# A change to a kernel

A Trainium2 kernel in raw Bass for eight cores. Each change is traced through the code before it is run; then its result is given, and at the end why.

## The inputs

From the reference program:

~~~python
kernel_name = 'mk_macaron_d1_jaxref_2048_daf3ff'
def setup_inputs(seed: int = 0):
    np.random.seed(seed)
    _w = jnp.asarray
    def _L0_attn_setup():
        import jax, jax.numpy as jnp
        import numpy as np
        HIDDEN = 2048
        NUM_HEADS = 16
        HEAD_DIM = 128
        BLOCK_SIZE = 64
        NUM_ACTIVE_BLOCKS = 4
        NEG_INF = -1e+30
        def _block_diagonal_additive_mask(seq_len: int) -> jnp.ndarray:
            bandwidth = NUM_ACTIVE_BLOCKS // 2
            bid = jnp.arange(seq_len) // BLOCK_SIZE
            active = jnp.abs(bid[:, None] - bid[None, :]) <= bandwidth
            return jnp.where(active, 0.0, NEG_INF).astype(jnp.float32)
        key = jax.random.key(seed)
        k0, k1, k2, k3, k4 = jax.random.split(key, 5)
        B, S = (2, 2048)
        scale = 1.0 / np.sqrt(HIDDEN)
        return {'hidden_states': jax.random.normal(k0, (B, S, HIDDEN), dtype=jnp.float32), 'Wq': jax.random.normal(k1, (HIDDEN, NUM_HEADS * HEAD_DIM), dtype=jnp.float32) * scale, 'Wk': jax.random.normal(k2, (HIDDEN, NUM_HEADS * HEAD_DIM), dtype=jnp.float32) * scale, 'Wv': jax.random.normal(k3, (HIDDEN, NUM_HEADS * HEAD_DIM), dtype=jnp.float32) * scale, 'Wo': jax.random.normal(k4, (NUM_HEADS * HEAD_DIM, HIDDEN), dtype=jnp.float32) * scale}
    _L0_attn_in = _L0_attn_setup()
    def _L0_ffn_setup():
        import jax, jax.numpy as jnp
        import numpy as np
        B, S, D, K, R = (4, 2048, 2048, 8, 64)
        key = jax.random.key(seed)
        ks = jax.random.split(key, 7)
        x = jax.random.normal(ks[0], (B, S, D), dtype=jnp.float32)
        U = jax.random.normal(ks[1], (K, D, R), dtype=jnp.float32) * 0.02
        V = jax.random.normal(ks[2], (K, R, D), dtype=jnp.float32) * 0.02
        W1 = jax.random.normal(ks[3], (D, D), dtype=jnp.float32) * 0.02
        b1 = jnp.zeros((D,), dtype=jnp.float32)
        W2 = jax.random.normal(ks[4], (D, K), dtype=jnp.float32) * 0.02
        b2 = jnp.zeros((K,), dtype=jnp.float32)
        return {'x': x, 'U': U, 'V': V, 'W1': W1, 'b1': b1, 'W2': W2, 'b2': b2}
    _L0_ffn_in = _L0_ffn_setup()
    _d = {
        "L0_attn_hidden_states": _L0_attn_in["hidden_states"],
        "L0_attn_Wq": _L0_attn_in["Wq"],
        "L0_attn_Wk": _L0_attn_in["Wk"],
        "L0_attn_Wv": _L0_attn_in["Wv"],
        "L0_attn_Wo": _L0_attn_in["Wo"],
        "L0_ffn_U": _L0_ffn_in["U"],
        "L0_ffn_V": _L0_ffn_in["V"],
        "L0_ffn_W1": _L0_ffn_in["W1"],
        "L0_ffn_b1": _L0_ffn_in["b1"],
        "L0_ffn_W2": _L0_ffn_in["W2"],
        "L0_ffn_b2": _L0_ffn_in["b2"],
    }
    _x0 = _d["L0_attn_hidden_states"]
    _d["L0_attn_hidden_states"] = jax.random.normal(jax.random.fold_in(jax.random.key(seed), 1), (4, 4096, 2048), dtype=_x0.dtype)
    del _x0
    return _d
~~~

## The kernel

This version passes the check below. Parts that the changes do not touch are left out, as marked.

~~~python
from collections import deque
from contextlib import ExitStack
import numpy as np
import ml_dtypes
import concourse.bass as bass
import concourse.mybir as mybir
from concourse.bass_utils import run_bass_kernel_spmd
F32 = mybir.dt.float32
BF16 = mybir.dt.bfloat16
AF = mybir.ActivationFunctionType
ALU = mybir.AluOpType
AX = mybir.AxisListType
BF = ml_dtypes.bfloat16
D = 2048
NT = 17
NQ = 16
NEG = -1.0e30
EPS = 1e-5
QSCALE = float(128 ** -0.5)
GROUPS = [(0, 3), (3, 2), (5, 3), (8, 3), (11, 3), (14, 3)]
QGROUPS = [(0, 3), (3, 2), (5, 3), (8, 3), (11, 3), (14, 2)]
NG = 6
GROUP_OF = {t: g for g, (a, n) in enumerate(GROUPS) for t in range(a, a + n)}
PAIRS = 8
# ... lines 25 to 28 left out
        self.h, self.name, self.n, self.at, self.known = h, name, 0, {}, known
    def mark(self, key, by=1):
        self.n += by
        self.at[key] = self.n
        return self.h, by
# ... lines 34 to 37 left out
class Waiter:
    def __init__(self, e):
        self.e, self.seen = e, {}
    def wait_ge(self, sig, key):
        v = sig.of(key)
        if self.seen.get(sig.name, 0) < v:
            self.seen[sig.name] = v
            self.e.wait_ge(sig.h, v)
    def own(self, sig):
        if self.seen.get(sig.name, 0) < sig.n:
            self.seen[sig.name] = sig.n
            self.e.wait_ge(sig.h, sig.n)
def tiles(L, g):
    a, n = (GROUPS if L == "a" else QGROUPS)[g]
    return range(a, a + n)
def schedule():
    steps = []
    go = steps.append
# ... lines 56 to 61 left out
    tb = {"n": 0, "first": {}}
    hs = {"a": 0, "c": 0}
# ... lines 64 to 70 stand in the diff
    soft_at = [None]
    def load_x(t, w1=None):
# ... lines 73 to 89 stand in the diff
        hs[L] += 1
        go(("w1", L, g, e, i, before))
        logits(L)
        go(("relu", L, g, e, i, s))
        lg_late[L] = (g, e, s)
    def logits(L):
        if lg_late[L] is not None:
            g, e, s = lg_late[L]
            lg_late[L] = None
            go(("logits", L, g, e, s, soft_at[0]))
# ... lines 100 to 103 left out
    def vu(L, g, filler):
        ts = list(tiles(L, g))
        n = len(ts)
        held = []
        def z(t, i):
            s = zs[L]
            zs[L] += 1
            go(("z", L, g, t, i, s))
            return s
        def zturn(t, s):
            k = zts[L]
            zts[L] += 1
            go(("zturn", L, g, t, s, tb["n"], k))
            tb["n"] += 1
            return k
        for t in range(n):
            i, before = r(("dve_z", (L, g, t)))
            go(("v", L, g, t, i, before))
            if t == 0 and (L, g) not in soft:
                logits(L)
                softmax(L, g)
            held.append(z(t, i) if t < 2 else i)
        zT = [zturn(0, held[0])]
        if n == 3:
            held[2] = z(2, held[2])
        filler()
        for t in range(1, n):
            zT.append(zturn(t, held[t]))
        for t in range(n):
            for cg in range(4):
                i, before = r(("dve_u", (L, ts[t], cg)))
                go(("u", L, g, ts[t], cg, zT[t], i, before))
# ... lines 136 to 246 stand in the diff
    bank["at"] %= 4
    tb["first"]["attention"] = tb["n"]
# ... lines 249 to 260 left out
    for pr in range(PAIRS):
        for g in range(NG):
            work = [("k", 0), ("k", 1), ("q", 0), ("q", 1)]
            work += [("v", k) for k in range(GROUPS[g][1])]
            for n, (kind, k) in enumerate(work):
# ... lines 266 to 277 stand in the diff
                    elif pr == PAIRS - 1:
                        go(("load_wo", 0))
# ... lines 280 to 294 left out
    def wo(t, cg):
        i, before = r(("dve_x2", (t, cg)))
# ... lines 297 to 302 left out
    for cg in range(4):
# ... lines 304 to 314 left out
        for cg in range(4):
# ... lines 316 to 333 left out
    for cg in range(4):
# ... lines 335 to 342 left out
    where = {4: 0, 5: 1, 0: 0, 1: 1, 2: 0, 3: 1}
    def load_x2(t):
# ... lines 345 to 377 stand in the diff
                softmax("c", 4)
# ... lines 379 to 401 stand in the diff
                f()
        if g + 1 < 4:
            vu("c", g, lambda: w1("c", g + 1, 0))
        else:
            vu("c", g, lambda: logits("c"))
    return steps, xslot, where, tb["first"], units[0]
def emit(known):
# ... lines 409 to 421 stand in the diff
    didb = nc.dram_tensor("d_idb", [128, 128], BF16, kind="ExternalInput")
# ... lines 423 to 429 stand in the diff
    def at(name, off, cols, dt):
        return nc.alloc_sbuf_tensor_at(name, [128, cols], dt, offset=base + off)
# ... lines 432 to 434 left out
    def S(name):
        if name not in sigs:
            sigs[name] = Signal(ctx.enter_context(nc.semaphore(name)), name, known)
        return sigs[name]
    def view(t, off, *dims):
        return bass.AP(t, off, [[t.ap().ap[0][0], 128], *[list(d) for d in dims]])
# ... lines 441 to 450 stand in the diff
    xoff = [0, 12288, 20480, 32768, 45056, 57344]
    xn2T = [at(f"xn2T{g}", xoff[g], 16 * 128 * GROUPS[g][1], BF16) for g in range(NG)]
# ... lines 453 to 456 left out
    wS = {(n, s): at(f"w{n}S{s}", slab[s] + 8192 * j, 4096, BF16)
# ... lines 458 to 463 left out
    Wo = [at(f"Wo{s}", woff[s], 8192, BF16) for s in range(4)]
# ... lines 465 to 467 left out
    W1c = [at(f"W1c{s}", o, 8192, BF16) for s, o in enumerate((73728, 122880, 0, 16384))]
    Vc = at("Vc", 147456, 8192, BF16)
    Uc = at("Uc", 32768, 8192, BF16)
# ... lines 471 to 485 left out
    lnb = [tiny(f"lnb{s}", 24 * 3, F32) for s in range(2)]
    mvb = [tiny(f"mvb{s}", 6, F32) for s in range(2)]
    sdb = [tiny(f"sdb{s}", 9, F32) for s in range(2)]
# ... lines 489 to 499 left out
    V = {"a": Va, "c": Vc}
    U = {"a": Ua, "c": Uc}
    xnT = {"a": xnTa, "c": xnTc}
    xnb = {"a": xna, "c": xnc}
    hT = {"a": hTa, "c": hTc}
    zt = {"a": zta, "c": ztc}
    zTb = {"a": zTa, "c": zTc}
    def xbuf(L, t):
# ... lines 508 to 523 stand in the diff
    last_unit = {}
    unit_of = {}
    for st in steps:
# ... lines 527 to 529 left out
    last_v = {"a": {}, "c": {}}
    for st in steps:
        if st[0] == "v":
            last_v[st[1]][st[2]] = (st[1], st[2], st[3])
    soft_order = {L: [st[2] for st in steps if st[0] == "softmax" and st[1] == L] for L in "ac"}
    def o_stores(t):
# ... lines 536 to 541 stand in the diff
        sp = Waiter(e)
        for st in steps:
            kind = st[0]
            if kind == "load_x":
                _, t, s, before, w1 = st
                if before is not None:
                    sp.wait_ge(S("dve_xn"), ("ln2", before))
                    if before < NQ:
                        sp.wait_ge(S(f"x1_stored{s}"), before)
                if w1 is not None:
                    sp.wait_ge(S("w1_loaded_a" + ("lo0" if w1 == 0 else "lo1")), w1)
                e.dma_start(Xa[s][:, :], dx[t * 128:(t + 1) * 128, :]).then_inc(
                    *S(f"x_loaded{s}").mark(t, 16))
            elif kind == "store" and st[1] == "a":
                t = st[2]
                if t < NQ:
                    sp.wait_ge(S("dve_u"), ("a", t, 3))
                    s = xslot[("a", t)]
# ... lines 560 to 579 stand in the diff
                if u >= NP:
                    sp.wait_ge(S("pe_o"), u - NP)
# ... lines 582 to 584 left out
            elif kind == "store_o":
                _, u, pr, t = st
                sp.wait_ge(S("dve_o"), u)
                e.dma_start(od[t * 128:(t + 1) * 128, pr * 256:(pr + 1) * 256],
                            ost[u % 4][:, :]).then_inc(*S(f"o_stored{u % 4}").mark(u, 16))
            elif kind == "load_x2" or kind == "load_x1" and st[1] >= 5:
                _, t, s, before = st
                if before[0] == "proj":
                    sp.wait_ge(S("pe_proj"), before[1:])
# ... lines 594 to 628 left out
            elif kind == "store":
                t = st[2]
                s = xslot[("c", t)]
                sp.wait_ge(S("dve_u"), ("c", t, 3))
                e.dma_start(dy[t * 128:(t + 1) * 128, :], Xc[s][:, :]).then_inc(
                    *S(f"y_stored{s}").mark(t, 16))
        for t in range(NQ):
            sp.wait_ge(S(f"y_stored{xslot[('c', t)]}"), t)
    def gpsimd(e):
        gp = Waiter(e)
        for st in steps:
            kind = st[0]
# ... lines 641 to 678 stand in the diff
                gp.wait_ge(S(f"x1_stored{xslot[('a', t)]}"), t)
                e.dma_start(Xc[s][:, :], x1d[t * 128:(t + 1) * 128, :]).then_inc(
                    *S(f"x1_early{t}").mark(t, 16))
            elif kind == "load_wo":
# ... lines 683 to 689 stand in the diff
                if s == 0:
                    gp.wait_ge(S("pe_o"), n_units - 1)
                    for name, u in o_stores(NQ - 1):
# ... lines 693 to 705 stand in the diff
        def turn_bank(n):
            if n == tb_first["last"] or n == tb_first["last"] + 1:
                pe.wait_ge(S("act_p"), (n_units - 1, 1))
            elif n >= 2:
                pe.wait_ge(S("act_turned"), ("n", n - 2))
            pe.wait_ge(S("const_idb"), 0)
# ... lines 712 to 721 stand in the diff
                                         (n % 2) * 1024 + (j + 1) * 128],
                                      b[:, c * 128:(c + 1) * 128], idb[:, :])
                ins.then_inc(*S("pe_turned").mark(n))
                S("pe_turned").at[("xn", L, xn, half)] = S("pe_turned").n
            elif kind == "w1":
                _, L, g, e1, i, before = st
                w = len(tiles(L, g)) * 128
                if L == "a" and e1 < 4 and e1 % 4 >= 2:
                    pe.wait_ge(S("w1_loaded_ahi0"), 0)
                else:
# ... lines 732 to 738 stand in the diff
                                   W1[L][e1 // 4][:, c * 512 + (e1 % 4) * 128:
                                                  c * 512 + (e1 % 4 + 1) * 128],
                                   src[:, c * w:(c + 1) * w], start=(c == 0), stop=(c == 15))
                ins.then_inc(*S("pe_w1").mark((L, g, e1)))
            elif kind == "logits":
                _, L, g, e1, s, softmax_before = st
# ... lines 745 to 779 left out
            elif kind == "u":
                _, L, g, t, cg, k, i, before = st
                pe.wait_ge(S(f"u_loaded_{L}"), 0)
                pe.wait_ge(S("act_turned"), ("z", L, k))
# ... lines 784 to 788 left out
                ins.then_inc(*S("pe_u").mark((L, t, cg)))
                S("pe_u").at[("zT", L, k)] = S("pe_u").n
            elif kind == "proj":
                _, pk, pr, g, k, i, before = st
                s = pr % 2
                a, n = GROUPS[g] if pk != "q" else QGROUPS[g]
# ... lines 795 to 801 stand in the diff
                    if pk == "v":
# ... lines 803 to 811 left out
                ins.then_inc(*S("pe_proj").mark((pk, pr, g, k)))
                S("pe_proj").at[(pr, g)] = S("pe_proj").n
            elif kind == "scores":
                _, u, pr, t = st
# ... lines 816 to 851 left out
            elif kind == "wo":
                _, t, cg, i, before = st
# ... lines 854 to 856 left out
                pe.wait_ge(S(f"wo_loaded{cg}"), cg)
# ... lines 858 to 864 left out
                ins.then_inc(*S("pe_wo").mark((t, cg)))
    def vector(e):
        dve = Waiter(e)
# ... lines 868 to 904 stand in the diff
                n = len(tiles(L, g))
# ... lines 906 to 908 left out
                ch = S("dve_soft")
# ... lines 910 to 915 left out
                e.tensor_add(three(lgb), three(pL, col), view(B2b, 0, (0, n), (1, 8))).then_inc(
                    *S("dve_logits").mark((L, g)))
                dve.own(S("dve_logits"))
                e.tensor_reduce(m, three(lgb), AX.X, ALU.max).then_inc(*ch.mark("at"))
# ... lines 920 to 923 left out
                e.tensor_reduce(s, three(exb), AX.X, ALU.add).then_inc(*ch.mark("at"))
                dve.own(ch)
                e.reciprocal(r, s).then_inc(*ch.mark("at"))
                dve.own(ch)
                e.scalar_tensor_tensor(three(al), three(exb), 0.5, wide(8), ALU.mult,
                                       ALU.mult).then_inc(*ch.mark((L, g)))
            elif kind == "z":
                _, L, g, t, i, s = st
                dve.wait_ge(S("pe_v"), (L, g, t))
# ... lines 933 to 940 stand in the diff
                    *S("dve_z").mark((L, g, t)))
            elif kind == "u":
                _, L, g, t, cg, k, i, before = st
                dve.wait_ge(S("pe_u"), (L, t, cg))
# ... lines 945 to 951 stand in the diff
                    lo = h * 512 + (320 if half == 0 else 0)
                    e.memset(pS[64 * half:64 * half + 64, lo:lo + 64], NEG).then_inc(
# ... lines 954 to 956 left out
            elif kind == "proj" and st[1] == "q":
                _, pk, pr, g, k, i, before = st
                a, n = QGROUPS[g]
# ... lines 960 to 965 stand in the diff
                _, u, pr, t = st
# ... lines 967 to 969 left out
                e.reduce_max(a[:, 0:2], view(pS, c0, (512, 2), (1, w)), AX.X, negate=True).then_inc(
                    *S("dve_max").mark(u))
            elif kind == "values":
                _, u, pr, t = st
                a = att[u % 8]
                dve.wait_ge(S("act_p"), (u, 1))
                e.reciprocal(a[:, 4:6], a[:, 2:4]).then_inc(*S("dve_rs").mark(u))
# ... lines 977 to 983 left out
            elif kind == "wo":
                _, t, cg, i, before = st
                s = x2_slot[t]
                xs = Xc[s][:, cg * 512:(cg + 1) * 512]
                if t < 5:
                    dve.wait_ge(S(f"x1_early{t}"), t)
                else:
                    dve.wait_ge(S(f"xc_loaded{s}"), ("load_x1", t))
                dve.wait_ge(S("pe_wo"), (t, cg))
                e.tensor_add(xs, xs, R[i][:, :]).then_inc(*S("dve_x2").mark((t, cg)))
    def scalar(e):
        act = Waiter(e)
        for name, dst, src in (("b1", b1T, db1), ("b2", B2b, db2), ("idb", idb, didb)):
            e.dma_start(dst[:, :], src[:, :]).then_inc(*S("const_" + name).mark(0, 16))
# ... lines 998 to 1022 stand in the diff
            elif kind == "relu":
                _, L, g, e1, i, s = st
                w = len(tiles(L, g)) * 128
                act.wait_ge(S("pe_w1"), (L, g, e1))
# ... lines 1027 to 1031 left out
            elif kind == "softmax":
                _, L, g = st
# ... lines 1034 to 1037 left out
            elif kind == "zturn":
                _, L, g, t, s, n, k = st
                act.wait_ge(S("pe_turned"), n)
                if k >= 3:
                    act.wait_ge(S("pe_u"), ("zT", L, k - 3))
                e.copy(zTb[L][k % 3][:, :], pT[:, (n % 2) * 1024: (n % 2) * 1024 + 512]).then_inc(
                    *S("act_turned").mark(("n", n)))
                S("act_turned").at[("z", L, k)] = S("act_turned").n
            elif kind == "proj" and st[1] != "q":
                _, pk, pr, g, k, i, before = st
                a, n = GROUPS[g]
                w = n * 128
# ... lines 1050 to 1059 stand in the diff
                else:
                    t = a + k
                    e.copy(Vb[pr % 2][:, t * 256:(t + 1) * 256], R[i][:, 0:256]).then_inc(
                        *S("act_kv").mark((pk, pr, g, k)))
            elif kind == "scores":
                _, u, pr, t = st
# ... lines 1066 to 1077 left out
    x2_again = set()
    for st in steps:
# ... lines 1080 to 1084 left out
    for st in steps:
# ... lines 1086 to 1097 left out
    return emit(known)[0]
def _host_inputs(L0_attn_hidden_states, L0_attn_Wq, L0_attn_Wk, L0_attn_Wv,
# ... lines 1100 to 1114 stand in the diff
    b1t = np.ascontiguousarray(np.asarray(L0_ffn_b1, np.float32).reshape(16, 128).T)
    b2b = np.ascontiguousarray(
# ... lines 1117 to 1121 left out
    for core in range(8):
        b, half = core // 2, core % 2
# ... lines 1124 to 1137 left out
        b, half = core // 2, core % 2
# ... lines 1139 to 1141 left out
~~~

## The check

Each version is built for the chip and then run in the instruction-level simulator with its race detector on. The run must end, and the outputs must be finite and agree with the reference within bounds. A version can fail by a data race, a semaphore race, a deadlock, NaN or inf, wrong values, a read of memory that it has not written, or a refusal by the build. The simulator fills memory that was never written with NaN and refuses most reads of bytes that still belong to an earlier tile.

## Change 1, to the kernel above

~~~diff
--- before.py
+++ after.py
@@ -64,7 +64,7 @@
     zs = {"a": 0, "c": 0}
     zts = {"a": 0, "c": 0}
     xn = {"a": 0, "c": 0}
-    xs = deque((s, None) for s in range(7))
+    xs = deque((s, None) for s in range(8))
     xslot = {}
     lg_late = {"a": None, "c": None}
     soft = set()
@@ -73,17 +73,39 @@
         s, before = xs.popleft()
         xslot[("a", t)] = s
         go(("load_x", t, s, before, w1))
-    def ln_stats(k, L, ts, use):
-        go(("ln_stats", k, L, tuple(ts), use))
-    def ln_apply(k, L, i, t, use):
+    norms = [0]
+    held_norm = {}
+    def ln_stats(L, t, use):
+        k = norms[0] % 2
+        norms[0] += 1
+        held_norm[(use, t)] = k
+        go(("ln_stats", k, L, t, use))
+    def ln_apply(L, t, use):
         n = xn[L]
         xn[L] = n + 1
-        go(("ln_apply", k, L, i, t, use, n))
+        go(("ln_apply", held_norm[(use, t)], L, t, use, n))
+        if use == "ln2":
+            go(("store_xn2", t, n))
+            xs.append((xslot[("a", t)], t))
         return n
-    def ln_turn(L, n, dst, g, w, i, t, use):
+    def pe_turn(L, g, t, n, use):
+        ts = list(tiles(L, g))
         for half in range(2):
-            go(("ln_turn", L, n, half, dst, g, w, i, t, use, tb["n"]))
+            go(("ln_turn", L, n, half, g, len(ts), ts.index(t), t, use, tb["n"]))
             tb["n"] += 1
+    def dma_turn(L, g, t, n, use):
+        ts = list(tiles(L, g))
+        go(("dma_turn", L, n, g, len(ts), ts.index(t), t, use))
+    def norm_steps(L, ts, use, then=lambda t, n: None):
+        ts = list(ts)
+        out = [lambda: ln_stats(L, ts[0], use)]
+        for i, t in enumerate(ts):
+            def step(i=i, t=t):
+                if i + 1 < len(ts):
+                    ln_stats(L, ts[i + 1], use)
+                then(t, ln_apply(L, t, use))
+            out.append(step)
+        return out
     def w1(L, g, e):
         i, before = r(("act_h", (L, g, e)))
         s = hs[L]
@@ -136,111 +158,69 @@
             go(("store", L, ts[t]))
             if L == "c":
                 xc_free.append((xslot[("c", ts[t])], "y", ts[t]))
-    def ln2_do(g, i):
-        t = GROUPS[g][0] + i
-        n = ln_apply(1, "a", i, t, "ln2")
-        xs.append((xslot[("a", t)], t))
-        return n
-    def ln2_part(g):
-        n = GROUPS[g][1]
-        kept = {}
-        def begin():
-            ln_stats(1, "a", tiles("a", g), "ln2")
-            for i in range(min(2, n)):
-                kept[i] = ln2_do(g, i)
-        def one(i):
-            def run():
-                ln_turn("a", kept[i], "xn2s", g, n, i, GROUPS[g][0] + i, "ln2")
-                if i == n - 1:
-                    go(("store_xn2", g))
-                if i == 0 and n == 3:
-                    kept[2] = ln2_do(g, 2)
-            return run
-        return begin, [one(i) for i in range(n)]
-    def ln1_part(g):
-        n = GROUPS[g][1]
-        a = GROUPS[g][0]
-        kept = {}
-        def begin():
-            ln_stats(0, "a", tiles("a", g), "ln1")
-            for i in range(min(2, n)):
-                kept[i] = ln_apply(0, "a", i, a + i, "ln1")
-        def one(i):
-            def run():
-                ln_turn("a", kept[i], "xnT", g, n, i, a + i, "ln1")
-                if i == 0 and n == 3:
-                    kept[2] = ln_apply(0, "a", 2, a + 2, "ln1")
-            return run
-        return begin, [one(i) for i in range(n)]
     for t in range(3):
         load_x(t)
     go(("weights_a",))
-    for t in range(3, 7):
+    for t in range(3, 8):
         load_x(t, 0 if t < 5 else 1)
-    for i, t in enumerate(tiles("a", 0)):
-        ln_stats(i % 2, "a", [t], "ln1")
-        n = ln_apply(i % 2, "a", 0, t, "ln1")
-        ln_turn("a", n, "xnT", 0, 3, i, t, "ln1")
-    b1, t1 = ln1_part(1)
+    for t in tiles("a", 0):
+        ln_stats("a", t, "ln1")
+        pe_turn("a", 0, t, ln_apply("a", t, "ln1"), "ln1")
+    first = norm_steps("a", tiles("a", 1), "ln1", lambda t, n: turn1.append((t, n)))
+    turn1 = []
+    third = norm_steps("a", tiles("a", 2), "ln1", lambda t, n: dma_turn("a", 2, t, n, "ln1"))
     for s in range(4):
         for e in range(4 * s, 4 * s + 4):
             w1("a", 0, e)
-            if e == 0:
-                b1()
-            if e in (2, 3):
-                t1[e - 2]()
+            if s == 0 and e < 3:
+                first[e]()
+            if s == 0 and e >= 2:
+                t, n = turn1[e - 2]
+                pe_turn("a", 1, t, n, "ln1")
         for e in range(4 * s, 4 * s + 4):
             w1("a", 1, e)
             if e == 12:
                 softmax("a", 0)
-    vu("a", 0, lambda: None)
-    logits("a")
+            if s == 2:
+                third[e - 8]()
+    vu("a", 0, lambda: logits("a"))
     softmax("a", 1)
-    begin, turns = ln2_part(0)
-    begin()
-    for f in turns:
-        f()
-    load_x(7)
-    begin1, turns1 = ln1_part(2)
-    begin1()
     vu("a", 1, lambda: None)
-    for f in turns1:
-        f()
     w1("a", 2, 0)
     for g in range(2, NG):
         hooks = {}
-        b2, t2 = ln2_part(g - 1)
-        hooks[0] = [b2]
-        for i, f in enumerate(t2):
-            hooks.setdefault(5 + i, []).append(f)
+        def hook(e, f):
+            hooks.setdefault(e, []).append(f)
+        before = list(range(0, 5)) if g == 2 else list(tiles("a", g - 1))
+        for i, f in enumerate(norm_steps("a", before, "ln2")):
+            hook(i + 1, f)
         if g + 1 < NG:
-            b1, t1 = ln1_part(g + 1)
             def more_x(g=g):
                 for t in tiles("a", g + 1):
                     if ("a", t) not in xslot:
                         load_x(t)
-            hooks.setdefault(7, []).append(more_x)
-            hooks.setdefault(8, []).append(b1)
-            for i, f in enumerate(t1):
-                hooks.setdefault(12 + i, []).append(f)
+            hook(len(before) + 1, more_x)
+            for i, f in enumerate(norm_steps("a", tiles("a", g + 1), "ln1",
+                                             lambda t, n, g=g: dma_turn("a", g + 1, t, n, "ln1"))):
+                hook(11 + i, f)
         else:
-            hooks.setdefault(8, []).append(lambda: go(("slabs", 0)))
+            hook(8, lambda: go(("slabs", 0)))
             for e, gs in ((4, (0,)), (8, (1, 2)), (12, (3,))):
-                hooks.setdefault(e, []).append(
-                    lambda gs=gs, e=e: [go(("load_xn2T", q, e - 1)) for q in gs])
-        for f in hooks.pop(0, []):
-            f()
+                hook(e, lambda gs=gs, e=e: [go(("load_xn2T", t, e - 1))
+                                            for q in gs for t in tiles("a", q)])
         for e in range(1, 16):
             w1("a", g, e)
             for f in hooks.pop(e, []):
                 f()
+        assert not hooks
         if g + 1 < NG:
             vu("a", g, lambda: w1("a", g + 1, 0))
         else:
-            go(("load_xn2T", 4, 15))
+            for t in tiles("a", 4):
+                go(("load_xn2T", t, 15))
             vu("a", g, lambda: logits("a"))
-    begin, turns = ln2_part(NG - 1)
-    begin()
+    tail = norm_steps("a", tiles("a", NG - 1), "ln2")
+    tail[0]()
     events = {}
     slot = [0]
     bank["of"] = 4
@@ -266,12 +246,14 @@
                 i, before = r(("dve_q" if kind == "q" else "act_kv", (kind, pr, g, k)))
                 go(("proj", kind, pr, g, k, i, before))
                 if pr == 0 and g == 0:
-                    if n >= 4:
-                        turns[n - 4]()
+                    if n == 0:
+                        go(("mask",))
+                    if n in (0, 1, 2):
+                        tail[n + 1]()
                     if n == 6:
-                        go(("mask",))
                         go(("slabs", 1))
-                        go(("load_xn2T", 5, None))
+                        for t in tiles("a", NG - 1):
+                            go(("load_xn2T", t, None))
                 if n == 0 and g == 0:
                     if 0 < pr < PAIRS - 1:
                         go(("slabs", pr + 1))
@@ -345,33 +327,16 @@
         s, *before = xc_free.popleft()
         xslot[("c", t)] = s
         go(("load_x2", t, s, tuple(before)))
-    def ln3_part(g):
-        n = QGROUPS[g][1]
-        a = QGROUPS[g][0]
-        kept = {}
-        def begin():
-            ln_stats(0, "c", tiles("c", g), "ln3")
-            for i in range(min(2, n)):
-                kept[i] = ln_apply(0, "c", i, a + i, "ln3")
-        def one(i):
-            def run():
-                ln_turn("c", kept[i], "xnT", g, n, i, a + i, "ln3")
-                if i == 0 and n == 3:
-                    kept[2] = ln_apply(0, "c", 2, a + 2, "ln3")
-            return run
-        return begin, [one(i) for i in range(n)]
-    begin, turns = ln3_part(4)
-    begin()
-    for f in turns:
+    def ln3(g, turn):
+        return norm_steps("c", tiles("c", g), "ln3", lambda t, n: turn("c", g, t, n, "ln3"))
+    for f in ln3(4, pe_turn):
         f()
+    ln35, ln30 = ln3(5, dma_turn), ln3(0, dma_turn)
     for s in range(4):
         for e in range(4 * s, 4 * s + 4):
             w1("c", 4, e)
-            if e == 0:
-                b5, t5 = ln3_part(5)
-                b5()
-            if e in (2, 3):
-                t5[e - 2]()
+            if e < 3:
+                ln35[e]()
         for e in range(4 * s, 4 * s + 4):
             w1("c", 5, e)
             if e == 12:
@@ -379,23 +344,20 @@
             if e == 3:
                 for t in tiles("c", 0):
                     load_x2(t)
-            if e == 8:
-                b0, t0 = ln3_part(0)
-                b0()
+            if 8 <= e < 11:
+                ln30[e - 8]()
     vu("c", 4, lambda: None)
     logits("c")
     softmax("c", 5)
-    vu("c", 5, lambda: [f() for f in t0])
+    vu("c", 5, ln30[3])
     w1("c", 0, 0)
     for g in range(0, 4):
         hooks = {}
         if g + 1 < 4:
             for t in tiles("c", g + 1):
                 load_x2(t)
-            b1, t1 = ln3_part(g + 1)
-            hooks[5] = [b1]
-            for i, f in enumerate(t1):
-                hooks[10 + 2 * i] = [f]
+            for i, f in enumerate(ln3(g + 1, dma_turn)):
+                hooks[5 + i] = [f]
         for e in range(1, 16):
             w1("c", g, e)
             for f in hooks.pop(e, []):
@@ -409,13 +371,13 @@
     nc = bass.Bass("TRN2", target_bir_lowering=False)
     steps, xslot, where, tb_first, n_units = schedule()
     dx = nc.dram_tensor("x", [NT * 128, D], F32, kind="ExternalInput")
-    dw1 = nc.dram_tensor("w1", [D, D], F32, kind="ExternalInput")
-    dwq = nc.dram_tensor("wq", [D, D], F32, kind="ExternalInput")
-    dwk = nc.dram_tensor("wk", [D, D], F32, kind="ExternalInput")
-    dwv = nc.dram_tensor("wv", [D, D], F32, kind="ExternalInput")
-    dwo = nc.dram_tensor("wo", [D, D], F32, kind="ExternalInput")
-    dvf = nc.dram_tensor("vflat", [D, 512], F32, kind="ExternalInput")
-    duf = nc.dram_tensor("uflat", [512, D], F32, kind="ExternalInput")
+    dw1 = nc.dram_tensor("w1", [512, 8192], F32, kind="ExternalInput")
+    dwq = nc.dram_tensor("wq", [1024, 4096], F32, kind="ExternalInput")
+    dwk = nc.dram_tensor("wk", [1024, 4096], F32, kind="ExternalInput")
+    dwv = nc.dram_tensor("wv", [1024, 4096], F32, kind="ExternalInput")
+    dwo = nc.dram_tensor("wo", [512, 8192], F32, kind="ExternalInput")
+    dvf = nc.dram_tensor("vflat", [128, 8192], F32, kind="ExternalInput")
+    duf = nc.dram_tensor("uflat", [128, 8192], F32, kind="ExternalInput")
     dw2 = nc.dram_tensor("w2p", [128, 128], F32, kind="ExternalInput")
     db1 = nc.dram_tensor("b1t", [128, 16], F32, kind="ExternalInput")
     db2 = nc.dram_tensor("b2b", [128, 8], F32, kind="ExternalInput")
@@ -423,7 +385,7 @@
     dy = nc.dram_tensor("y", [NQ * 128, D], F32, kind="ExternalOutput")
     x1d = nc.dram_tensor("x1d", [NQ * 128, D], F32, kind="Internal")
     x2d = nc.dram_tensor("x2d", [NQ * 128, D], F32, kind="Internal")
-    xn2d = nc.dram_tensor("xn2d", [128, 16 * NT * 128], BF16, kind="Internal")
+    xn2d = nc.dram_tensor("xn2d", [NT * 128, D], BF16, kind="Internal")
     od = nc.dram_tensor("od", [NQ * 128, D], BF16, kind="Internal")
     ctx = ExitStack()
     base = (nc.sbuf_base + 31) // 32 * 32
@@ -441,10 +403,10 @@
     W1a = [at(f"W1a{s}", 16384 * s, 8192, BF16) for s in range(4)]
     Va = at("Va", 65536, 8192, BF16)
     Ua = at("Ua", 81920, 8192, BF16)
-    Xa = [at(f"Xa{s}", 98304 + 8192 * s, D, F32) for s in range(7)]
+    xaoff = [98304, 147456, 114688, 122880, 131072, 139264, 106496, 180224]
+    Xa = [at(f"Xa{s}", o, D, F32) for s, o in enumerate(xaoff)]
     xnTa = [at(f"xnTa{s}", 155648 + 12288 * s, 16 * 384, BF16) for s in range(2)]
-    xn2s = at("xn2s", 180224, 16 * 384, BF16)
-    xna = [at(f"xna{s}", 192512 + 4096 * s, D, BF16) for s in range(2)]
+    xna = [at(f"xna{s}", 188416 + 4096 * s, D, BF16) for s in range(3)]
     hTa = [at(f"hTa{s}", 200704 + 768 * s, 384, BF16) for s in range(3)]
     zta = [at(f"zta{s}", 203008 + 1024 * s, 512, BF16) for s in range(2)]
     zTa = [at(f"zTa{s}", 205056 + 1024 * s, 512, BF16) for s in range(3)]
@@ -508,16 +470,8 @@
         return X[L][xslot[(L, t)]]
     def xnt(L, g):
         return xnT[L][g % 2] if L == "a" else xnT[L][where[g]]
-    def w_cols(dram, col0, width):
-        n = dram.shape[1]
-        return bass.AP(dram, col0, [[n, 128], [128 * n, 16], [1, width]])
-    def w_rows(dram, row0):
-        return bass.AP(dram, row0 * D, [[D, 128], [128 * D, 4], [1, D]])
-    def xn2_rows(g):
-        a, n = GROUPS[g]
-        return bass.AP(xn2d, a * 128, [[16 * NT * 128, 128], [NT * 128, 16], [1, n * 128]])
-    def wcol(t, off, width):
-        return view(t, off, (512, 16), (1, width))
+    def block(dram, i):
+        return dram[i * 128:(i + 1) * 128, :]
     def unit(t):
         j0 = 1 if t == 0 else 0
         return j0, j0 * 128, 384 - j0 * 128
@@ -536,6 +490,22 @@
         u = unit_of[(PAIRS - 1, t)]
         return [(f"o_stored{v % 4}", v) for v in range(u - 3, u + 1)]
     before_c = {0: 4, 1: 5, 2: 0, 3: 1}
+    xn_size = {"a": 3, "c": 2}
+    xn_goes = {}
+    for st in steps:
+        if st[0] == "ln_turn":
+            xn_goes[(st[1], st[2])] = ("pe_turned", ("xn", st[1], st[2], 1))
+        elif st[0] == "dma_turn":
+            xn_goes[(st[1], st[2])] = (f"xn_turned_{st[1]}{st[2] % xn_size[st[1]]}", st[2])
+        elif st[0] == "store_xn2":
+            xn_goes[("a", st[2])] = (f"xn2_stored{st[2] % 3}", st[2])
+    turned = {}
+    for st in steps:
+        if st[0] == "ln_turn":
+            turned[(st[8], st[7])] = ("act_turned", (st[8], st[7], 1))
+        elif st[0] == "dma_turn":
+            turned[(st[7], st[6])] = xn_goes[(st[1], st[2])]
+    xn2_of = {st[1]: st[2] for st in steps if st[0] == "store_xn2"}
     def w1_key(e):
         return ("lo" if e % 4 < 2 else "hi", e // 4)
     def sync(e):
@@ -560,20 +530,36 @@
                     e.dma_start(x1d[t * 128:(t + 1) * 128, :], Xa[s][:, :]).then_inc(
                         *S(f"x1_stored{s}").mark(t, 16))
             elif kind == "store_xn2":
-                g = st[1]
+                _, t, n = st
+                sp.wait_ge(S("dve_xn"), ("ln2", t))
+                e.dma_start(xn2d[t * 128:(t + 1) * 128, :], xna[n % 3][:, :]).then_inc(
+                    *S(f"xn2_stored{n % 3}").mark(n, 16))
+            elif kind == "dma_turn":
+                _, L, n, g, w, i, t, use = st
+                sp.wait_ge(S("dve_xn"), (use, t))
+                if L == "a":
+                    sp.wait_ge(S("pe_v"), last_v["a"][g - 2])
+                elif g in before_c:
+                    sp.wait_ge(S("pe_v"), last_v["c"][before_c[g]])
+                else:
+                    sp.wait_ge(S("pe_proj"), (PAIRS - 1, 5))
+                z = xn_size[L]
+                e.dma_start_transpose(view(xnt(L, g), i * 128, (128 * w, 16), (1, 128)),
+                                      xnb[L][n % z][:, :]).then_inc(
+                    *S(f"xn_turned_{L}{n % z}").mark(n, 16))
+            elif kind == "load_xn2T":
+                _, t, after = st
+                g = GROUP_OF[t]
                 a, n = GROUPS[g]
-                sp.wait_ge(S("act_turned"), ("ln2", a + n - 1, 1))
-                e.dma_start(bass.AP(xn2d, a * 128, [[16 * NT * 128, 128], [NT * 128, 16],
-                                                    [1, n * 128]]),
-                            view(xn2s, 0, (n * 128, 16), (1, n * 128))).then_inc(
-                    *S(f"xn2_stored{g}").mark(g, 16))
-            elif kind == "load_xn2T" and st[2] is not None:
-                _, g, after = st
-                a, n = GROUPS[g]
-                sp.wait_ge(S("pe_w1"), ("a", NG - 1, after))
-                sp.wait_ge(S(f"xn2_stored{g}"), g)
-                e.dma_start(view(xn2T[g], 0, (n * 128, 16), (1, n * 128)),
-                            xn2_rows(g)).then_inc(*S(f"xn2T_loaded{g}").mark(g, 16))
+                if after is None:
+                    sp.wait_ge(S("pe_v"), last_v["a"][NG - 1])
+                    sp.wait_ge(S("pe_w1"), ("a", NG - 1, 15))
+                else:
+                    sp.wait_ge(S("pe_w1"), ("a", NG - 1, after))
+                sp.wait_ge(S(f"xn2_stored{xn2_of[t] % 3}"), xn2_of[t])
+                e.dma_start_transpose(view(xn2T[g], (t - a) * 128, (n * 128, 16), (1, 128)),
+                                      xn2d[t * 128:(t + 1) * 128, :]).then_inc(
+                    *S(f"xn2T_loaded{t}").mark(t, 16))
             elif kind == "scores":
                 _, u, pr, t = st
                 sp.wait_ge(S("act_p"), (u, 1))
@@ -641,38 +627,29 @@
             if kind == "weights_a":
                 for h, name in enumerate(("lo", "hi")):
                     e.dma_start(view(W1a[0], h * 256, (512, 16), (1, 256)),
-                                w_cols(dw1, h * 256, 256)).then_inc(
+                                bass.AP(dw1, h * 256, [[8192, 128], [512, 16], [1, 256]])).then_inc(
                         *S(f"w1_loaded_a{name}0").mark(0, 16))
                 e.dma_start(W2b[:, :], dw2[:, :]).then_inc(*S("w2_loaded").mark(0, 16))
                 for s in range(1, 4):
-                    e.dma_start(wcol(W1a[s], 0, 512), w_cols(dw1, s * 512, 512)).then_inc(
+                    e.dma_start(W1a[s][:, :], block(dw1, s)).then_inc(
                         *S(f"w1_loaded_alo{s}").mark(s, 16))
-                e.dma_start(wcol(Va, 0, 512), w_cols(dvf, 0, 512)).then_inc(
+                e.dma_start(Va[:, :], dvf[:, :]).then_inc(
                     *S("v_loaded_a").mark(0, 16))
-                e.dma_start(view(Ua, 0, (D, 4), (1, D)), w_rows(duf, 0)).then_inc(
+                e.dma_start(Ua[:, :], duf[:, :]).then_inc(
                     *S("u_loaded_a").mark(0, 16))
             elif kind == "slabs":
                 pr = st[1]
                 s = pr % 2
                 if pr < 2:
-                    for t in ((10, 11, 12) if pr == 0 else (14, 15, 16)):
+                    for t in ((11, 12, 13) if pr == 0 else (10, 14, 16)):
                         if t < NQ:
                             gp.wait_ge(S(f"x1_stored{xslot[('a', t)]}"), t)
                         gp.wait_ge(S("dve_xn"), ("ln2", t))
                 else:
                     gp.wait_ge(S("pe_proj"), (pr - 2, NG - 1))
                 for n, src in (("k", dwk), ("q", dwq), ("v", dwv)):
-                    e.dma_start(view(wS[(n, s)], 0, (256, 16), (1, 256)),
-                                w_cols(src, pr * 256, 256)).then_inc(
+                    e.dma_start(wS[(n, s)][:, :], block(src, pr)).then_inc(
                         *S(f"slab_{n}{s}").mark(pr, 16))
-            elif kind == "load_xn2T" and st[2] is None:
-                g = st[1]
-                n = GROUPS[g][1]
-                gp.wait_ge(S("pe_v"), last_v["a"][NG - 1])
-                gp.wait_ge(S("pe_w1"), ("a", NG - 1, 15))
-                gp.wait_ge(S(f"xn2_stored{g}"), g)
-                e.dma_start(view(xn2T[g], 0, (n * 128, 16), (1, n * 128)),
-                            xn2_rows(g)).then_inc(*S(f"xn2T_loaded{g}").mark(g, 16))
             elif kind == "load_x1" and st[1] < 5:
                 _, t, s, before = st
                 gp.wait_ge(S("pe_proj"), before[1:])
@@ -683,7 +660,7 @@
                 cg = st[1]
                 gp.wait_ge(S("pe_proj"), (PAIRS - 2, 5) if cg == 0 else
                            (PAIRS - 1, {1: 1, 2: 2, 3: 4}[cg]))
-                e.dma_start(wcol(Wo[cg], 0, 512), w_cols(dwo, cg * 512, 512)).then_inc(
+                e.dma_start(Wo[cg][:, :], block(dwo, cg)).then_inc(
                     *S(f"wo_loaded{cg}").mark(cg, 16))
             elif kind == "load_w1c":
                 s = st[1]
@@ -693,13 +670,13 @@
                         gp.wait_ge(S(name), u)
                 else:
                     gp.wait_ge(S("pe_wo"), (NQ - 1, s - 1))
-                e.dma_start(wcol(W1c[s], 0, 512), w_cols(dw1, s * 512, 512)).then_inc(
+                e.dma_start(W1c[s][:, :], block(dw1, s)).then_inc(
                     *S(f"w1_loaded_clo{s}").mark(s, 16))
             elif kind == "weights_c":
                 gp.wait_ge(S("pe_wo"), (NQ - 1, 3))
-                e.dma_start(wcol(Vc, 0, 512), w_cols(dvf, 0, 512)).then_inc(
+                e.dma_start(Vc[:, :], dvf[:, :]).then_inc(
                     *S("v_loaded_c").mark(0, 16))
-                e.dma_start(view(Uc, 0, (D, 4), (1, D)), w_rows(duf, 0)).then_inc(
+                e.dma_start(Uc[:, :], duf[:, :]).then_inc(
                     *S("u_loaded_c").mark(0, 16))
     def tensor(e):
         pe = Waiter(e)
@@ -712,10 +689,10 @@
         for st in steps:
             kind = st[0]
             if kind == "ln_turn":
-                _, L, xn, half, dst, g, w, i, t, use, n = st
+                _, L, xn, half, g, w, i, t, use, n = st
                 turn_bank(n)
                 pe.wait_ge(S("dve_xn"), (use, t))
-                b = xnb[L][xn % 2]
+                b = xnb[L][xn % xn_size[L]]
                 for j in range(8):
                     c = half * 8 + j
                     ins = e.transpose(pT[:, (n % 2) * 1024 + j * 128:
@@ -732,7 +709,9 @@
                     pe.wait_ge(S(f"w1_loaded_{L}lo{e1 // 4}"), e1 // 4)
                 if before is not None:
                     pe.wait_ge(S(before[0]), before[1])
-                pe.wait_ge(S("act_turned"), ("ln1" if L == "a" else "ln3", tiles(L, g)[-1], 1))
+                for t in tiles(L, g):
+                    name, key = turned[("ln1" if L == "a" else "ln3", t)]
+                    pe.wait_ge(S(name), key)
                 src = xnt(L, g)
                 for c in range(16):
                     ins = e.matmul(R[i][:, 0:w],
@@ -795,7 +774,8 @@
                 sw = GROUPS[g][1] * 128
                 w = n * 128
                 pe.wait_ge(S(f"slab_{pk}{s}"), pr)
-                pe.wait_ge(S(f"xn2T_loaded{g}"), g)
+                for t in ((a + k,) if pk == "v" else range(a, a + n)):
+                    pe.wait_ge(S(f"xn2T_loaded{t}"), t)
                 pe.wait_ge(S(before[0]), before[1])
                 ws = wS[(pk, s)]
                 for c in range(16):
@@ -868,37 +848,35 @@
         for st in steps:
             kind = st[0]
             if kind == "ln_stats":
-                _, k, L, ts, use = st
-                n = len(ts)
+                _, k, L, t, use = st
                 ch = S("dve_ln")
-                lns, mv, sd = lnb[k], mvb[k], sdb[k]
-                for i, t in enumerate(ts):
-                    if use == "ln1":
-                        dve.wait_ge(S(f"x_loaded{xslot[(L, t)]}"), t)
-                    elif use == "ln3" and ("load_x2", t) in x2_again:
-                        dve.wait_ge(S(f"xc_loaded{xslot[(L, t)]}"), ("load_x2", t))
-                    elif use == "ln3":
-                        dve.wait_ge(S("dve_x2"), (t, 3))
-                    else:
-                        dve.wait_ge(S("dve_u"), ("a", t, 3))
-                    for j in range(4):
-                        e.bn_stats(lns[:, i * 24 + j * 6: i * 24 + j * 6 + 6],
-                                   xbuf(L, t)[:, j * 512:(j + 1) * 512]).then_inc(*ch.mark("at"))
-                    dve.own(ch)
-                    e.bn_aggr(mv[:, 2 * i:2 * i + 2], lns[:, i * 24:(i + 1) * 24]).then_inc(
-                        *ch.mark("at"))
+                if use == "ln1":
+                    dve.wait_ge(S(f"x_loaded{xslot[(L, t)]}"), t)
+                elif use == "ln3" and ("load_x2", t) in x2_again:
+                    dve.wait_ge(S(f"xc_loaded{xslot[(L, t)]}"), ("load_x2", t))
+                elif use == "ln3":
+                    dve.wait_ge(S("dve_x2"), (t, 3))
+                else:
+                    dve.wait_ge(S("dve_u"), ("a", t, 3))
+                for j in range(4):
+                    e.bn_stats(lnb[k][:, j * 6: j * 6 + 6],
+                               xbuf(L, t)[:, j * 512:(j + 1) * 512]).then_inc(*ch.mark("at"))
                 dve.own(ch)
-                e.tensor_scalar_add(sd[:, 0:n], view(mv, 1, (2, n)), EPS).then_inc(
-                    *S("dve_var").mark((use, ts[0])))
-                dve.wait_ge(S("act_root"), (use, ts[0]))
-                e.reciprocal(sd[:, 6:6 + n], sd[:, 3:3 + n]).then_inc(*ch.mark((use, ts[0])))
+                e.bn_aggr(mvb[k][:, 0:2], lnb[k][:, 0:24]).then_inc(*ch.mark("at"))
+                dve.own(ch)
+                e.tensor_scalar_add(sdb[k][:, 0:1], mvb[k][:, 1:2], EPS).then_inc(
+                    *S("dve_var").mark((use, t)))
             elif kind == "ln_apply":
-                _, k, L, i, t, use, xn = st
+                _, k, L, t, use, xn = st
+                dve.wait_ge(S("act_root"), (use, t))
+                e.reciprocal(sdb[k][:, 2:3], sdb[k][:, 1:2]).then_inc(*S("dve_ln").mark((use, t)))
                 dve.own(S("dve_ln"))
-                if xn >= 2:
-                    dve.wait_ge(S("pe_turned"), ("xn", L, xn - 2, 1))
-                e.tensor_scalar(xnb[L][xn % 2][:, :], xbuf(L, t)[:, :], mvb[k][:, 2 * i:2 * i + 1],
-                                sdb[k][:, 6 + i:7 + i], ALU.subtract, ALU.mult).then_inc(
+                z = xn_size[L]
+                if xn >= z:
+                    name, key = xn_goes[(L, xn - z)]
+                    dve.wait_ge(S(name), key)
+                e.tensor_scalar(xnb[L][xn % z][:, :], xbuf(L, t)[:, :], mvb[k][:, 0:1],
+                                sdb[k][:, 2:3], ALU.subtract, ALU.mult).then_inc(
                     *S("dve_xn").mark((use, t)))
             elif kind == "softmax":
                 _, L, g = st
@@ -933,8 +911,6 @@
                 dve.wait_ge(S("dve_soft"), (L, g))
                 if s >= 2:
                     dve.wait_ge(S("pe_turned"), ("z", L, s - 2))
-                elif L == "c":
-                    dve.wait_ge(S("pe_turned"), ("xn", "c", 1, 1))
                 e.tensor_mul(view(zt[L][s % 2], 0, (64, 8), (1, 64)),
                              view(R[i], 0, (64, 8), (1, 64)),
                              view(alb[g % 2], t * 8, (1, 8), (0, 64))).then_inc(
@@ -945,7 +921,7 @@
                 xs = xbuf(L, t)[:, cg * 512:(cg + 1) * 512]
                 e.tensor_add(xs, xs, R[i][:, :]).then_inc(*S("dve_u").mark((L, t, cg)))
             elif kind == "mask":
-                n = tb_first["attention"] + 5
+                n = tb_first["attention"] - 1
                 dve.wait_ge(S("act_turned"), ("n", n))
                 for q in range(4):
                     h, half = q // 2, q % 2
@@ -960,6 +936,9 @@
                 o = k * NQ * 128 + a * 128
                 w = n * 128
                 dve.wait_ge(S("pe_proj"), (pk, pr, g, k))
+                if pr == 1:
+                    for t in (14, 15, 16):
+                        dve.wait_ge(S(f"xn2_stored{xn2_of[t] % 3}"), xn2_of[t])
                 e.tensor_scalar_mul(Qb[pr % 2][:, o:o + w], R[i][:, 0:w], QSCALE).then_inc(
                     *S("dve_q").mark((pk, pr, g, k)))
             elif kind == "scores":
@@ -998,25 +977,14 @@
         for st in steps:
             kind = st[0]
             if kind == "ln_stats":
-                _, k, L, ts, use = st
-                n = len(ts)
-                act.wait_ge(S("dve_var"), (use, ts[0]))
-                e.activation(sdb[k][:, 3:3 + n], sdb[k][:, 0:n], AF.Sqrt).then_inc(
-                    *S("act_root").mark((use, ts[0])))
+                _, k, L, t, use = st
+                act.wait_ge(S("dve_var"), (use, t))
+                e.activation(sdb[k][:, 1:2], sdb[k][:, 0:1], AF.Sqrt).then_inc(
+                    *S("act_root").mark((use, t)))
             elif kind == "ln_turn":
-                _, L, xn, half, dst, g, w, i, t, use, n = st
+                _, L, xn, half, g, w, i, t, use, n = st
                 act.wait_ge(S("pe_turned"), n)
-                if dst == "xnT":
-                    out = xnt(L, g)
-                    if L == "a" and g >= 2:
-                        act.wait_ge(S("pe_v"), last_v["a"][g - 2])
-                    if L == "c" and g in before_c:
-                        act.wait_ge(S("pe_v"), last_v["c"][before_c[g]])
-                else:
-                    out = xn2s
-                    if g:
-                        act.wait_ge(S(f"xn2_stored{g - 1}"), g - 1)
-                e.copy(view(out, half * 8 * 128 * w + i * 128, (128 * w, 8), (1, 128)),
+                e.copy(view(xnt(L, g), half * 8 * 128 * w + i * 128, (128 * w, 8), (1, 128)),
                        view(pT, (n % 2) * 1024, (128, 8), (1, 128))).then_inc(
                     *S("act_turned").mark(("n", n)))
                 S("act_turned").at[(use, t, half)] = S("act_turned").n
@@ -1050,10 +1018,13 @@
                 act.wait_ge(S("pe_proj"), (pk, pr, g, k))
                 if pk == "k":
                     if pr == 0:
-                        act.wait_ge(S(f"x1_stored{xslot[('a', 13)]}"), 13)
-                        act.wait_ge(S("dve_xn"), ("ln2", 13))
-                    else:
-                        act.wait_ge(S("xn2_stored5"), 5)
+                        act.wait_ge(S(f"x1_stored{xslot[('a', 9)]}"), 9)
+                        act.wait_ge(S("dve_xn"), ("ln2", 9))
+                    elif pr == 1:
+                        act.wait_ge(S(f"x1_stored{xslot[('a', 15)]}"), 15)
+                        act.wait_ge(S("dve_xn"), ("ln2", 15))
+                        for t in (14, 15, 16):
+                            act.wait_ge(S(f"xn2_stored{xn2_of[t] % 3}"), xn2_of[t])
                     o = k * NT * 128 + a * 128
                     e.copy(Kb[pr % 2][:, o:o + w], R[i][:, 0:w]).then_inc(
                         *S("act_kv").mark((pk, pr, g, k)))
@@ -1100,15 +1071,17 @@
                  L0_attn_Wo, L0_ffn_U, L0_ffn_V, L0_ffn_W1, L0_ffn_b1,
                  L0_ffn_W2, L0_ffn_b2):
     x = np.asarray(L0_attn_hidden_states, dtype=np.float32)
-    w1 = np.ascontiguousarray(np.asarray(L0_ffn_W1, dtype=np.float32))
-    wq = np.ascontiguousarray(np.asarray(L0_attn_Wq, dtype=np.float32))
-    wk = np.ascontiguousarray(np.asarray(L0_attn_Wk, dtype=np.float32))
-    wv = np.ascontiguousarray(np.asarray(L0_attn_Wv, dtype=np.float32))
-    wo = np.ascontiguousarray(np.asarray(L0_attn_Wo, dtype=np.float32))
+    def runs(w, n):
+        w = np.asarray(w, dtype=np.float32).reshape(16, 128, n, D // n)
+        return np.ascontiguousarray(w.transpose(2, 1, 0, 3).reshape(n * 128, 16 * (D // n)))
+    w1, wo = runs(L0_ffn_W1, 4), runs(L0_attn_Wo, 4)
+    wq, wk, wv = runs(L0_attn_Wq, 8), runs(L0_attn_Wk, 8), runs(L0_attn_Wv, 8)
     U = np.asarray(L0_ffn_U, dtype=np.float32)
     V = np.asarray(L0_ffn_V, dtype=np.float32)
-    vflat = np.ascontiguousarray(V.transpose(2, 0, 1).reshape(D, 512))
-    uflat = np.ascontiguousarray(U.transpose(0, 2, 1).reshape(512, D))
+    vflat = np.ascontiguousarray(
+        V.transpose(2, 0, 1).reshape(16, 128, 512).transpose(1, 0, 2).reshape(128, 8192))
+    uflat = np.ascontiguousarray(
+        U.transpose(0, 2, 1).reshape(4, 128, D).transpose(1, 0, 2).reshape(128, 4 * D))
     W2 = np.asarray(L0_ffn_W2, dtype=np.float32)
     w2p = np.ascontiguousarray(
         W2.reshape(16, 128, 8).transpose(1, 0, 2).reshape(128, 128))
~~~

### Trace

1. Hunks in order.
- `xs` gets 8 slots.
- Norms become per-tile steps with `held_norm`. `pe_turn` keeps the PE transpose; `dma_turn` uses `xn_turned_*`. `ln_apply` for ln2 emits `store_xn2`.
- The schedule for `L = "a"` is rebuilt on `norm_steps`, and group 1's `logits` becomes `vu("a", 0)`'s filler.
- `mask` moves to n == 0; the tail norms run at n = 0, 1, 2; the c schedule uses `ln3`.
- The DRAM weights and `xn2d` change shape.
- `Xa` is permuted, `xn2s` goes, `xna` has three slots at 188416.
- SP gets `store_xn2`, `dma_turn` and every `load_xn2T`. GpSimd loses the last of these and its tile waits change.
- PE waits change to per-tile names; DVE and ACT get new reuse waits; the c wait in `z` goes; the host repacks weights.

2. Space. Xa slots take 98304 to 155648 plus 180224 to 188416, each 8192 bytes. xnTa takes 155648 to 180224. xna ends at 188416 + 3·4096 = 200704, exactly where `hTa` starts. No live overlap appears in the FFN phase.

3. Which tile is in which Xa slot? `xs` is refilled in ln2 order, so tile t gets t mod 8. Tiles 11, 12, 13 sit in slots 3, 4, 5: bytes 122880 to 147456. Tiles 16, 14, 10 sit in slots 0, 6, 2: 98304 to 122880. The old waits named tiles 10, 11, 12 and 14, 15, 16, which in the old t mod 7 placement cover the same two ranges. Both `slabs` wait lists therefore match. Tile 9 is at 147456 (the old slot 6 place, tile 13), and ACT waits for 9. Tile 15 is at 180224, waited for at `pr == 1`.

4. The ring of three xna buffers. Indices n = 0..4 go to PE, 5..7 by DMA, 8..12 are ln2 stores of tiles 0..4, and 13..15 are ln1 of tiles 8..10. Apply 8 waits for `xn_goes[("a", 5)]`, a completed transpose on `xn_turned_a2`; apply 11 waits for store 8; apply 33 (tile 16) waits for 30. Every reuse waits for that index's own completion. Two DMAs on one semaphore cannot both be in flight, since the second needs an apply that waited for the first. The count of 16 is thus unambiguous.

5. Tuple positions: `ln_turn` has t at 7 and use at 8; `dma_turn` has t at 6 and use at 7; `store_xn2` has n at 2. `turned`, `xn_goes` and `xn2_of` read exactly these.

6. Do norm slots k collide? Each step runs stats of the next tile, then apply of this one, so two are alive. In g = 2 the ln2 chain occupies e = 1..6 and ln1 11..14; in c, ln30[3] runs before the next chain begins. `reciprocal` is followed by `dve.own(S("dve_ln"))` before `tensor_scalar` reads `sdb[k][:, 2:3]`, the wait that the Trainium skill's VectorE page requires for a same-engine read after write. `act_root` guards the ScalarE root.

7. Can SP block itself? The group 2 transposes are emitted at e = 9..11 and wait for `last_v["a"][0]`, produced in `vu("a", 0)`. SP is stuck until then. Tiles 0..7 were already requested and weights are on GpSimd, so PE reaches those v matmuls. Applies 5, 6, 7 wait only for PE turns 2, 3, 4. At g = 3, `dma_turn` for group 4 waits for v of group 2, emitted at the end of the g = 2 iteration. In c, group 0 turns wait for v of group 4; apply 7 needs turn 5 and is put in the `vu("c", 5)` filler, after that v. No cycle closes.

8. load_x in g = 2: `more_x` is hooked at 6, after the last apply. Tiles 8, 9, 10 take slots 0, 1, 2 with before = 0, 1, 2, and SP waits for both `("ln2", before)` and `x1_stored`. `turn1` is filled at e = 1 and 2 and used at e = 2 and 3. Highest hook is 14, so `assert not hooks` holds.

9. xn2T over W1a: group 0 ends at 12288 and waits for e = 3; groups 1 and 2 end at 32768 and wait for 7; group 3 ends at 45056 and waits for 11; group 4 ends at 57344 and waits for 15; group 5 reaches 69632, over Va, and adds the last pe_v. Each also waits for its tile's store. PE waits per tile on `xn2T_loaded{t}`.

10. The transposes: all are issued from SP, a single stream, so the DMA page's corruption between two transposing streams does not arise. Data are 2-byte, destinations are SBUF, rows are 128. The destination view (128w, 16), (1, 128) at i·128 equals the layout that ACT writes for PE turns. Whether the builder accepts this three-dimensional destination is not in printed lines.

11. Mask. It now waits for `tb_first["attention"] - 1`, the last z turn; no ln2 turns follow in attention, so this is the last ACT read of pT. Earlier ACT copies are before it in ACT order. For c, the first two turns wait for act_p, the rest for n − 2.

12. Attention buffers over xna. K of pair 1 waits for stores of 14, 15, 16 on ACT, and Q of pair 1 does so on DVE. V of pair 1 is on ACT after K. The offsets of the remaining attention buffers are left out, so a pair 0 buffer inside 192512 to 200704 cannot be excluded by printed lines.

13. The removed wait in `z` for c: `pe_v` of (c, 4, 0) comes after the PE turns in PE order, and MATMULs complete in program order, so the dropped wait was implied. c group 5 transposes wait for `dve_xn`, which DVE reaches after all its `wo` adds, hence after every PE `wo`.

14. Host packing: `runs` yields row n·128 + p, column c·width + j; `block(dram, i)` yields exactly the SBUF layout. The half loads for W1a[0] use row step 8192, chunk step 512, width 256: right. vflat is chunk by 512, uflat chunk by 2048, as before. The fp32 to bf16 casts stay on GpSimd.

15. The moved `logits` runs after `zturn(0)`, once, before `softmax("a", 1)`; `soft_at` is still the softmax of group 0.

16. No fault was met. The riskiest new access is the overwrite of xna while SP is still reading it; `dve.wait_ge(S(name), key)` in `ln_apply`, and the pair 1 waits, close it. Remaining doubt lies in unprinted attention offsets and the transpose's builder rules. The forecast is a pass.

Verdict before the run: it passes the check (chance of passing: 76 in 100).

### Result

The version passed the check. It also gave the right result on a Trainium2 chip.

## Why change 1 passed

A near version deadlocked:

~~~text
DeadlockException: Deadlock detected!
simulate(): machine quiescent with 5 timeline(s) still parked — deadlock:
  Core 0: DVE waits for SP, SP waits for PE, PE waits for DVE.
  Core 0: DVE is stuck at I-5157 (EventSemaphore, just before kernel.py:878): xn_turned_c1 (Sem183) is 16 and must be >= 32. SP I-1052 (DmaTransposeAnt, kernel.py:547) would add 16, but comes 1 instruction after I-1051, where SP is stuck; 5 more instructions would add to it.
[cut]
~~~

From that version to this one:

~~~diff
--- before.py
+++ after.py
@@ -345,10 +345,10 @@
                 for t in tiles("c", 0):
                     load_x2(t)
-            if 8 <= e < 12:
+            if 8 <= e < 11:
                 ln30[e - 8]()
     vu("c", 4, lambda: None)
     logits("c")
     softmax("c", 5)
-    vu("c", 5, lambda: None)
+    vu("c", 5, ln30[3])
     w1("c", 0, 0)
     for g in range(0, 4):
~~~

The most fragile spot is the two-slot `xnb["c"]` ring. Group 4 takes indices 0 to 2 by PE, group 5 takes 3 and 4 by DMA, and group 0 takes 5 to 7. Apply 7 (tile 2) reuses slot 1, so DVE waits for `xn_goes[("c", 5)]`. That is the second transpose on `xn_turned_c1`, since index 3 gives 16 and index 5 gives 32. SP holds index 5 at `sp.wait_ge(S("pe_v"), last_v["c"][before_c[g]])`, which is the last v of group 4 and is emitted in `vu("c", 4)`.

The near version ran `ln30[3]` at e == 11, before `vu("c", 4)`. DVE therefore stopped at 16 of 32 ahead of `softmax("c", 4)`, while PE needed later DVE work before it could reach that v. This is the printed ring of DVE, SP and PE. The exact PE wait is not named; it is likely the logits step's `softmax_before` or a result bank.

Here `vu("c", 5, ln30[3])` places apply 7 after all of `vu("c", 4)`, so v can finish first. The rule comes from the code and the message: each engine runs its waits in program order, and a wait must not precede work that its own signal needs.

The trace in hindsight. The forecast was right. Step 7 decided it: it named group 0's wait for v of group 4, apply 7's need of turn 5, and the filler that comes after that v. It left untraced the leg by which PE waits for DVE. Step 12 rested on left-out offsets and step 10 on unprinted builder rules. The build and the run settle the transpose's acceptance; the run in the simulator and the right result on the chip showed no harm from the attention offsets.

To carry over. When a PE transpose becomes a DMA transpose that waits for a later matmul, check that no engine needed by that matmul waits for the transpose earlier in its own order, especially where a two-slot ring is reused.
